# A change to a kernel

A Trainium2 kernel in raw Bass. Each change is traced through the code before it is run; then its result is given, and at the end why.

## The inputs

From the reference program:

~~~python
kernel_name = 'mk_adaln_d2_jaxref_r8_11a483'
~~~

The reference program's inputs, by name, type and shape:

~~~text
L0_attn_inputs: float32 [8, 1024, 128]
L0_attn_Wq: float32 [128, 32]
L0_attn_Wk: float32 [128, 32]
L0_attn_Wvdown: float32 [128, 32]
L0_attn_Wvup: float32 [32, 128]
L0_ffn_Wg: float32 [128, 128]
L0_ffn_bg: float32 [128]
L0_ffn_We: float32 [8, 128, 128]
L0_ffn_be: float32 [8, 128]
L0_c: float32 [8, 128]
L0_wmod: float32 [128, 768]
L1_attn_Wq: float32 [128, 128]
L1_attn_Wk: float32 [128, 128]
L1_attn_Wv: float32 [128, 128]
L1_attn_Wout: float32 [128, 128]
L1_attn_bout: float32 [128]
L1_ffn_W1: float32 [8, 512, 128]
L1_ffn_b1: float32 [8, 512]
L1_ffn_W2: float32 [8, 128, 512]
L1_ffn_b2: float32 [8, 128]
L1_c: float32 [8, 128]
L1_wmod: float32 [128, 768]
~~~

## The kernel

This version passes the check below. Parts that the changes do not touch are left out, as marked.

~~~python
import numpy as np
import concourse.bass as bass
import concourse.mybir as mybir
F32 = mybir.dt.float32
BF16 = mybir.dt.bfloat16
U32 = mybir.dt.uint32
ALU = mybir.AluOpType
ACT = mybir.ActivationFunctionType
AX = mybir.AxisListType
P = 128
B, N, C = 8, 1024, 128
T = N // P
D0 = 32
EXPERTS = 8
HEADS, DH = 16, 8
INTER = 512
KC = INTER // P
BANK = 512
HALVES = N // BANK
EPS = 1e-5
NEG = float(np.finfo(np.float32).min)
PARTS = 3
Q_PART = (0, 0, 0, 1, 1, 2)
K_PART = (0, 1, 2, 0, 1, 0)
K_MAX = 96
K_EXP = K_MAX + PARTS
GROUP = 4
GROUPS = HEADS // GROUP
SLOTS = 3
VW = DH + 1
LEAD = 3
class Semaphores:
    def __init__(self, nc, ctx):
        self.nc, self.ctx, self.made, self.value = nc, ctx, {}, {}
    def mark(self, name, by):
        if name not in self.made:
            self.made[name] = self.ctx.enter_context(self.nc.semaphore(name))
            self.value[name] = 0
        self.value[name] += by
        return name, self.value[name]
class Queue:
    def __init__(self, engine, sems):
        self.engine, self.sems, self.reached = engine, sems, {}
    def wait(self, *marks):
        for m in marks:
            if m is not None and self.reached.get(m[0], 0) < m[1]:
                self.reached[m[0]] = m[1]
                self.engine.wait_ge(self.sems.made[m[0]], m[1])
    def raises(self, instruction, signal, by):
        if signal is None:
            return None
        m = self.sems.mark(signal, by)
        instruction.then_inc(self.sems.made[signal], by)
        return m
    def do(self, issue, signal=None):
        return self.raises(issue(self.engine), signal, 1)
    def dma(self, out, in_, signal):
        return self.raises(self.engine.dma_start(out, in_), signal, 16)
class Bank:
    def __init__(self, view):
        self.view, self.free = view, None
class Ring:
    def __init__(self, banks):
        self.banks, self.at = banks, 0
    def take(self):
        self.at += 1
        return self.banks[(self.at - 1) % len(self.banks)]
def build(nc, ctx, x_in, Wq0, Wk0, Wvdown, Wvup, Wg, bg, We, be, c0, wmod0,
          Wq1, Wk1, Wv1, Wout, bout, W1, b1, W2, b2, c1, wmod1, consts, select, out):
    sems = Semaphores(nc, ctx)
    pe, act, dve, pool, sp = (Queue(e, sems) for e in (nc.tensor, nc.scalar, nc.vector, nc.gpsimd, nc.sync))
    def sb(name, shape, dt=F32):
        return ctx.enter_context(nc.sbuf_tensor(name, shape, dt))
    psum = [ctx.enter_context(nc.psum_tensor(f"psum{i}", [P, BANK], F32)) for i in range(8)]
    pv_psum = psum[0]
    pv_bank = Bank(pv_psum[:, :])
    ring = Ring([Bank(t[:, :]) for t in psum[1:]])
    def take():
        bank = ring.take()
        pe.wait(bank.free)
        return bank
    const_sb = sb("consts", [P, 2 * P + EXPERTS])
    ident, tril, iota8 = const_sb[:, 0:P], const_sb[:, P:2 * P], const_sb[:, 2 * P:]
    ident_bf = sb("ident_bf", [P, P], BF16)
# ... lines 85 to 88 left out
    wg, we = sb("wg", [C, C]), sb("we", [C, EXPERTS, C])
# ... lines 90 to 98 left out
    xn_f, hT_f = sb("xn_f", [P, T, C]), sb("hT_f", [C, N])
    st_f, mv_f, sm_f = sb("st_f", [P, T, 6]), sb("mv_f", [P, T, 2]), sb("sm_f", [P, 3, T])
    wv0b = sb("wv0b", [C, C])
    qk1_parts = [sb("q1_parts", [P, PARTS, N], BF16), sb("k1_parts", [P, PARTS, N], BF16)]
    qk0_parts = qk1_parts[0][0:2 * D0, :, :]
    rest = sb("rest", [P, N])
    q0_ops, k0_ops = qk1_parts[1][0:3 * D0, 0:2, :], sb("k0_ops", [3 * D0, 2, N], BF16)
    v0 = sb("v0", [P, T, C + 1])
    v0_later = sb("v0_later", [P, T - 1, C + 1])
# ... lines 108 to 110 left out
    mx0 = sb("mx0", [P, T])
    top8, idx8 = sb("top8", [P, T, 8]), sb("idx8", [P, T, 8], U32)
    eidx, eidx_f = sb("eidx", [P, T], U32), sb("eidx_f", [P, T])
    ngmx, gsum, gp = sb("ngmx", [P, T]), sb("gsum", [P, T]), sb("gp", [P, T])
    onehot = sb("onehot", [P, T, PARTS, EXPERTS], BF16)
    onehotT = sb("onehotT", [PARTS * EXPERTS, N], BF16)
    hm = sb("hm", [C, EXPERTS, P])
    q_ops = sb("q_ops", [P, SLOTS, GROUP, N], BF16)
    k_ops = sb("k_ops", [P, SLOTS, GROUP, N], BF16)
    v1 = [sb(f"v1_{i}", [P, T, HEADS, VW]) for i in range(2)]
    p_sb = [sb(f"p{i}", [P, N]) for i in range(4)]
    mx = [sb(f"row_max{i}", [P, GROUP * T, HALVES]) for i in range(2)]
    nm = sb("nm", [P, GROUP * T])
    nm_f, nm_r = sb("nm_f", [GROUP * T, P]), sb("nm_r", [GROUP * T, P])
    nm_parts = [sb(f"nm_parts{i}", [GROUP * T, PARTS, P], BF16) for i in range(2)]
    o_sb = sb("o_sb", [P, BANK])
    numer = [sb(f"numer{i}", [HEADS * DH, N]) for i in range(2)]
    sums = sb("sums", [HEADS * T, P])
    over_sums = sb("over_sums", [HEADS * DH, N])
    xn_b = sb("xn_b", [P, T, C])
    hT_b = sb("hT_b", [C, N])
    st_b, mv_b, sm_b = sb("st_b", [P, T, 6]), sb("mv_b", [P, T, 2]), sb("sm_b", [P, 3, T])
# ... lines 133 to 143 left out
    sums_dram = nc.dram_tensor("over_sums_rows", [HEADS, N], F32, kind="Internal").ap()
    parts_dram = nc.dram_tensor("parts", [2, 2, PARTS, P, N], BF16, kind="Internal").ap()
    def load(dst, src, signal="in_setup"):
        return sp.dma(dst, src, signal)
    x_loaded = {}
    def load_x(b, after=None):
        sp.wait(after)
        x_loaded[b] = sp.dma(xs[b % 4][:, :, :], x_in[b].rearrange("(t p) c -> p t c", p=P), f"in_x{b % 4}")
    load_x(0)
    for dst, src in ((const_sb[:, :], consts), (c_sb[:, 0, :], c0), (c_sb[:, 1, :], c1),
                     (wmod[0][:, :, :], wmod0.rearrange("k (j c) -> k j c", c=C)),
                     (wmod[1][:, :, :], wmod1.rearrange("k (j c) -> k j c", c=C)),
                     (wvd[:, :], Wvdown), (wvu[:, :], Wvup)):
        loaded = load(dst, src)
    loaded_first = loaded
    for dst, src in ((wqk0[:, 0:D0], Wq0), (wqk0[:, D0:], Wk0), (sel[:, :, :], select.rearrange("k (b p) -> k b p", p=P)),
                     (wg[:, :], Wg), (bg_rows[:, :], bg.partition_broadcast(P)),
                     (we[:, :, :], We.rearrange("e c f -> c e f")), (be_f[:, :], be),
                     (w_nat[:, 0, :], Wq1), (w_nat[:, 1, :], Wk1), (w_nat[:, 2, :], Wv1), (w_nat[:, 3, :], Wout),
                     (bout_rows[:, :], bout.partition_broadcast(P)),
                     (b1_nat[:, :], b1.rearrange("g (k o) -> (g k) o", o=P)), (b2_sb[:, :], b2)):
        loaded_rest = load(dst, src, "in_rest")
    load_x(1)
    k_zero = pool.do(lambda e: e.memset(k_ops[:, :, :, :].bitcast(F32), 0.0), "pool")
    mh_ready = dve.do(lambda e: e.memset(minus_half[:, :], -0.5), "dve")
    pv_bank.free = dve.do(lambda e: e.memset(pv_psum[:, :], 0.0), "dve")
    v0_ones = dve.do(lambda e: e.memset(v0[:, :, C:C + 1], 1.0), "dve")
    q_zero = dve.do(lambda e: e.memset(q_ops[:, :, :, :].bitcast(F32), 0.0), "dve")
    for v in v1:
        v1_ones = dve.do(lambda e, v=v: e.memset(v[:, :, :, DH:VW], 1.0), "dve")
    dve.wait(k_zero)
    k_ready = dve.do(lambda e: e.memset(k_ops[K_MAX:K_EXP, :, :, :], 1.0), "dve")
    act.wait(loaded_first)
    m = act.do(lambda e: e.activation(c_e[:, :, :], c_sb[:, :, :], ACT.Exp, scale=-1.0), "act")
    dve.wait(m)
    m = dve.do(lambda e: e.tensor_scalar(c_e[:, :, :], c_e[:, :, :], 1.0, None, ALU.add), "dve")
    dve.wait(m)
    m = dve.do(lambda e: e.reciprocal(c_e[:, :, :], c_e[:, :, :]), "dve")
    dve.wait(m)
    m = dve.do(lambda e: e.tensor_tensor(c_e[:, :, :], c_e[:, :, :], c_sb[:, :, :], op=ALU.mult), "dve")
    ident_ready = dve.do(lambda e: e.tensor_copy(ident_bf[:, :], ident), "dve")
    bank = take()
# ... lines 186 to 190 left out
    bank = take()
# ... lines 192 to 198 left out
    dve.do(lambda e, v=mod_view: e.tensor_copy(modT[:, :, 0::2, :], v[:, :, 0::2, :]), "dve")
    mod_ready = bank.free = dve.do(lambda e, v=mod_view: e.tensor_scalar(
        modT[:, :, 1::2, :], v[:, :, 1::2, :], 1.0, None, ALU.add), "dve")
    bank = take()
# ... lines 203 to 208 left out
    dve.do(lambda e, v=gate_view: e.tensor_scalar(gate_s, v, 0.0, 2.0, ALU.is_ge, ALU.mult), "dve")
# ... lines 210 to 217 left out
    bank = take()
# ... lines 219 to 221 left out
    bank = take()
# ... lines 223 to 226 left out
    act.wait(loaded_rest)
    wqk0_ready = act.do(lambda e: e.mul(wqk0[:, 0:D0], wqk0[:, 0:D0], D0 ** -0.5), "act")
    pe.wait(loaded_rest)
    bank = take()
    for j in range(4):
        m = pe.do(lambda e, j=j, v=bank.view: e.transpose(v[:, j * P:(j + 1) * P], w_nat[:, j, :], ident), "pe")
    act.wait(m)
    act.do(lambda e, v=bank.view: e.mul(wT1[:, 0:2, :], v[:, 0:2 * P].rearrange("p (j h) -> p j h", h=P), DH ** -0.25), "act")
    wT1_ready = bank.free = act.do(lambda e, v=bank.view: e.copy(
        wT1[:, 2:4, :], v[:, 2 * P:].rearrange("p (j h) -> p j h", h=P)), "act")
    bank = take()
    m = pe.do(lambda e, v=bank.view: e.transpose(v[:, 0:B * KC], b1_nat[:, :], ident[0:B * KC, 0:B * KC]), "pe")
    act.wait(m)
    b1T_ready = bank.free = act.do(lambda e, v=bank.view: e.copy(b1T[:, :], v[:, 0:B * KC]), "act")
    dve.wait(loaded_rest)
    m = dve.do(lambda e: e.tensor_copy(be_parts[:, 0, :], be_f[:, :]), "dve")
    dve.wait(m)
    m = dve.do(lambda e: e.tensor_tensor(be_r[:, :], be_f[:, :], be_parts[:, 0, :], op=ALU.subtract), "dve")
    dve.wait(m)
    m = dve.do(lambda e: e.tensor_copy(be_parts[:, 1, :], be_r[:, :]), "dve")
    dve.wait(m)
    m = dve.do(lambda e: e.tensor_tensor(be_parts[:, 2, :], be_r[:, :], be_parts[:, 1, :], op=ALU.subtract), "dve")
    sp.wait(m)
    for j in range(PARTS):
        be3_ready = sp.dma(be3[j * EXPERTS:(j + 1) * EXPERTS, :], be_parts[:, j, :], "be3")
    def normalize(src, ready, xn, xn_free, st, mv, sm):
        dve.wait(*ready)
        for t in range(T):
            m = dve.do(lambda e, t=t: e.bn_stats(st[:, t, :], src[:, t, :]), "dve")
            if t % 2:
                yield 0.25
        dve.wait(m)
        for t in range(T):
            m = dve.do(lambda e, t=t: e.bn_aggr(mv[:, t, :], st[:, t, :]), "dve")
        yield 0.25
        pool.wait(m, mh_ready)
        pool.do(lambda e: e.tensor_scalar(sm[:, 0, :], mv[:, :, 0], -1.0, 0.0, ALU.mult, ALU.add), "pool")
        m = pool.do(lambda e: e.tensor_scalar(sm[:, 1, :], mv[:, :, 1], 1.0, EPS, ALU.mult, ALU.add), "pool")
        pool.wait(m)
        m = pool.do(lambda e: e.tensor_tensor(sm[:, 2, :], sm[:, 1, :], minus_half[:, :], op=ALU.pow), "pool")
        pool.wait(m, xn_free)
        for t in range(T):
            m = pool.do(lambda e, t=t: e.tensor_scalar(
                xn[:, t, :], src[:, t, :], sm[:, 0, t:t + 1], sm[:, 2, t:t + 1], ALU.add, ALU.mult), "pool")
        for _ in range(4):
            yield 0.4
        return m
    def to_channels(xn, xn_ready, hT, hT_free, block, which, b):
        pe.wait(xn_ready, mod_ready)
        for half in range(HALVES):
            bank = take()
            for j in range(4):
                m = pe.do(lambda e, t=4 * half + j, o=bank.view[:, j * P:(j + 1) * P]: e.transpose(
                    o, xn[:, t, :], ident), "pe" if j == 3 else None)
            act.wait(m, hT_free, mod_ready)
            r = bank.free = act.do(lambda e, half=half, v=bank.view: e.activation(
                hT[:, half * BANK:(half + 1) * BANK], v, ACT.Identity,
                scale=modT[:, block, which + 1, b:b + 1], bias=modT[:, block, which, b:b + 1]), "act")
            yield 0.3
        return r, m
    state = {"hT_f": None, "xn_f": None, "rest": None, "wv0b": None, "ops0": None, "v0": None, "s0": [None, None],
             "p0T": [None, None], "onehotT": None, "hm": [None, None], "parts1": [None, None],
             "hT_b": wv0_ready, "xn_b": None, "over_sums": None, "w12": None, "qk0": None,
             "parts_read": [None, None]}
    gates_ready, qkv_ready, v1_ready, x2_ready = {}, {}, {}, {}
    gates_done, v1_done = {-3: None, -2: None, -1: None}, {-2: None, -1: None}
    numer_done, sums_done = {-2: gate_ready, -1: gate_ready}, {-1: None}
    def split_parts(parts, r, ready, rows):
        pool.wait(ready)
        m = pool.do(lambda e: e.tensor_tensor(r[0:rows, :], r[0:rows, :], parts[0:rows, 0, :], op=ALU.subtract), "pool")
        pool.wait(m)
        m = pool.do(lambda e: e.tensor_scalar(parts[0:rows, 1, :], r[0:rows, :], 1.0, 0.0, ALU.mult, ALU.add), "pool")
        pool.wait(m)
        return pool.do(lambda e: e.tensor_tensor(parts[0:rows, 2, :], r[0:rows, :], parts[0:rows, 1, :], op=ALU.subtract), "pool")
    def front(b):
        x, gate = xs[b % 4], gates[b % 3]
        bank = take()
        pe.wait(gate_ready, loaded_rest)
        m = pe.do(lambda e, v=bank.view: e.matmul(v, sel[:, b, :], gate_sb[:, :, :].rearrange("p j c -> p (j c)"),
                                                  start=True, stop=True), "pe")
        act.wait(m, gates_done[b - 3])
        gates_ready[b] = bank.free = act.do(lambda e, v=bank.view: e.copy(gate[:, :, :].rearrange("p j c -> p (j c)"), v), "act")
        pool.wait(gates_ready[b], wv0_ready, state["wv0b"])
        wv0b_ready = pool.do(lambda e: e.tensor_tensor(wv0b[:, :], wv0[:, :], gate[:, 0, :], op=ALU.mult), "pool")
        yield 0.5
        xn_ready = yield from normalize(x, [x_loaded[b]], xn_f, state["xn_f"], st_f, mv_f, sm_f)
        hT_ready, state["xn_f"] = yield from to_channels(xn_f, xn_ready, hT_f, state["hT_f"], 0, 0, b)
        for half in range(HALVES):
            cols = slice(half * BANK, (half + 1) * BANK)
            bank = take()
            pe.wait(hT_ready, wqk0_ready)
            m = pe.do(lambda e, cols=cols, v=bank.view: e.matmul(v[0:2 * D0, :], wqk0[:, :], hT_f[:, cols], start=True, stop=True), "pe")
            act.wait(m, state["qk0"], state["parts1"][0])
            act.do(lambda e, cols=cols, v=bank.view: e.copy(qk0_parts[:, 0, cols], v[0:2 * D0, :]), "act")
            act.wait(state["rest"])
            m = bank.free = act.do(lambda e, cols=cols, v=bank.view: e.copy(rest[0:2 * D0, cols], v[0:2 * D0, :]), "act")
            yield 0.5
        m = state["rest"] = split_parts(qk0_parts, rest, m, 2 * D0)
        sp.wait(m, state["ops0"], state["parts1"][1])
        lo, hi = qk0_parts[0:D0, :, :], qk0_parts[D0:2 * D0, :, :]
        for dst, src in ((q0_ops[0:D0, :, :], lo[:, 0:2, :]), (q0_ops[D0:2 * D0, 0, :], lo[:, 1, :]),
                         (q0_ops[D0:2 * D0, 1, :], lo[:, 0, :]), (q0_ops[2 * D0:, :, :], lo[:, 0:3:2, :]),
                         (k0_ops[0:D0, :, :], hi[:, 0:2, :]), (k0_ops[D0:2 * D0, :, :], hi[:, 0:2, :]),
                         (k0_ops[2 * D0:, 0, :], hi[:, 2, :]), (k0_ops[2 * D0:, 1, :], hi[:, 0, :])):
            ops0_ready = state["qk0"] = sp.dma(dst, src, "first_block_ops")
        yield 0.5
        for half in range(HALVES):
# ... lines 334 to 352 left out
        def scores(i):
            s, n = s0[i % 2], (i + 1) * P
            pool.wait(state["s0"][i % 2])
            if i < T - 1:
                marks = [pool.do(lambda e: e.memset(s[:, 0:P], NEG), "pool")]
            else:
                marks = []
            for c in range(0, n, BANK):
                w = min(BANK, n - c)
                bank = take()
                pe.wait(ops0_ready)
                for half in range(2):
                    m = pe.do(lambda e, half=half, c=c, w=w, v=bank.view: e.matmul(
                        v[:, 0:w], q0_ops[:, half, i * P:(i + 1) * P], k0_ops[:, half, c:c + w],
                        start=half == 0, stop=half == 1), "pe" if half else None)
                state["ops0"] = m
                act.wait(m, state["s0"][i % 2])
                m = bank.free = act.do(lambda e, c=c, w=w, v=bank.view: e.copy(s[:, P + c:P + c + w], v[:, 0:w]), "act")
                yield 0.3
            pool.wait(m)
            marks.append(pool.do(lambda e: e.tensor_tensor(s[:, n:n + P], s[:, n:n + P], tril, op=ALU.mult), "pool"))
            s_ready[i] = marks
        def softmax(i):
            s, n = s0[i % 2], (i + 1) * P
            dve.wait(*s_ready[i], state["rest"])
            m = dve.do(lambda e: e.tensor_scalar(rest[:, 0:n], s[:, P:P + n], 0.0, NEG, ALU.is_equal, ALU.mult), "dve")
            if n > BANK:
                yield 0.3
            dve.wait(m)
            m = dve.do(lambda e: e.tensor_tensor_reduce(
                out=s[:, P:P + n], in0=s[:, P:P + n], in1=rest[:, 0:n], scale=1.0, scalar=NEG,
                op0=ALU.add, op1=ALU.max, accum_out=mx0[:, i:i + 1]), "dve")
            state["rest"] = m
            if n > BANK:
                yield 0.3
            dve.wait(m)
            m = dve.do(lambda e: e.tensor_scalar(nm0[:, i:i + 1], mx0[:, i:i + 1], -1.0, None, ALU.mult), "dve")
            first = P if i == T - 1 else 0
            act.wait(m, *s_ready[i])
            p_ready[i] = act.do(lambda e: e.activation(s[:, first:P + n], s[:, first:P + n], ACT.Exp, bias=nm0[:, i:i + 1]), "act")
# ... lines 393 to 408 left out
        def times_v(i):
# ... lines 410 to 422 left out
            bank.free = dve.do(lambda e: e.scalar_tensor_tensor(
                x[:, i, :], o[:, 0:C], rs0[:, i:i + 1], x[:, i, :], ALU.mult, ALU.add), "dve")
            yield 0.22 * (i + 2)
            return bank.free
        for n in range(T + 3):
            if n >= 3:
                x1_ready = yield from times_v(n - 3)
            if 2 <= n < T + 2:
                yield from transpose_p(n - 2)
            if 1 <= n < T + 1:
                yield from softmax(n - 1)
            if n < T:
                yield from scores(n)
        xn_ready = yield from normalize(x, [x1_ready], xn_f, state["xn_f"], st_f, mv_f, sm_f)
        hT_ready, state["xn_f"] = yield from to_channels(xn_f, xn_ready, hT_f, state["hT_f"], 0, 2, b)
        logits = xn_f
        for half in range(HALVES):
            bank = take()
            pe.wait(hT_ready, loaded_rest)
            for j in range(4):
                t = 4 * half + j
                m = pe.do(lambda e, t=t, o=bank.view[:, j * C:(j + 1) * C]: e.matmul(
                    o, hT_f[:, t * P:(t + 1) * P], wg[:, :], start=True, stop=True), "pe" if j == 3 else None)
            dve.wait(m, state["xn_f"], loaded_rest)
            lg = bank.free = dve.do(lambda e, half=half, v=bank.view: e.tensor_tensor(
                logits[:, 4 * half:4 * half + 4, :], v.rearrange("p (t c) -> p t c", c=C),
# ... lines 449 to 482 left out
        bank = take()
        pe.wait(oh_ready, ident_ready)
        ohT = bank.view.bitcast(BF16)
        for t in range(T):
            m = pe.do(lambda e, t=t: e.transpose(ohT[0:PARTS * EXPERTS, t * P:(t + 1) * P],
                                                 onehot[:, t, :, :].rearrange("p r e -> p (r e)"), ident_bf[:, :]),
                      "pe" if t == T - 1 else None)
        act.wait(m, state["onehotT"])
        ohT_ready = bank.free = act.do(lambda e: e.copy(onehotT[:, :], ohT[0:PARTS * EXPERTS, :]), "act")
        yield 0.5
        picked = xn_f
        for t in range(T):
            for quad in range(EXPERTS // 4):
                bank = take()
                for j in range(4):
                    m = pe.do(lambda e, k=4 * quad + j, o=bank.view[:, j * P:(j + 1) * P]: e.matmul(
                        o, onehot[:, t, 0, k:k + 1].broadcast_to([P, P]), ident_bf[:, :], start=True, stop=True),
                        "pe" if j == 3 else None)
                dve.wait(m, state["hm"][quad])
                hm_ready = bank.free = dve.do(lambda e, quad=quad, t=t, v=bank.view: e.tensor_tensor(
                    hm[:, 4 * quad:4 * quad + 4, :], v.rearrange("p (k q) -> p k q", q=P),
                    hT_f[:, t * P:(t + 1) * P].unsqueeze(1).broadcast_to([C, 4, P]), op=ALU.mult), "dve")
                yield 0.35
            bank = take()
            o = bank.view[:, 0:C]
            pe.wait(ohT_ready, be3_ready)
            pe.do(lambda e, t=t: e.matmul(o, onehotT[:, t * P:(t + 1) * P], be3[:, :], start=True, stop=False))
            pe.wait(hm_ready)
            for k in range(EXPERTS):
                m = pe.do(lambda e, k=k: e.matmul(o, hm[:, k, :], we[:, k, :], start=False, stop=k == EXPERTS - 1),
                          "pe" if k % 4 == 3 else None)
                if k % 4 == 3:
                    state["hm"][k // 4] = m
            act.wait(m, gp_ready, exp_done)
            r = bank.free = act.do(lambda e, t=t: e.activation(picked[:, t, :], o, ACT.Relu, scale=gp[:, t:t + 1]), "act")
            yield 1.0
            if t % 4 == 3:
                tiles = slice(t - 3, t + 1)
                pool.wait(r)
                g = pool.do(lambda e, tiles=tiles: e.tensor_tensor(
                    picked[:, tiles, :], picked[:, tiles, :], gate[:, 1, :].unsqueeze(1).broadcast_to([P, 4, C]), op=ALU.mult), "pool")
                pool.wait(g)
                x2 = pool.do(lambda e, tiles=tiles: e.tensor_tensor(x[:, tiles, :], x[:, tiles, :], picked[:, tiles, :], op=ALU.add), "pool")
        state["hT_f"] = state["onehotT"] = m
        state["xn_f"] = x2
        yield 0.5
        xn_ready = yield from normalize(x, [x2], xn_f, state["xn_f"], st_f, mv_f, sm_f)
        x2_ready[b] = xn_ready
        hT_ready, state["xn_f"] = yield from to_channels(xn_f, xn_ready, hT_f, state["hT_f"], 1, 0, b)
        rests = (rest, xn_f[:, :, :].rearrange("p t c -> p (t c)"))
        for w, parts in enumerate(qk1_parts):
            r = rests[w]
            for half in range(HALVES):
# ... lines 536 to 538 left out
                m = pe.do(lambda e, w=w, cols=cols, v=bank.view: e.matmul(v, wT1[:, w, :], hT_f[:, cols], start=True, stop=True), "pe")
                act.wait(m, state["parts1"][w], state["ops0"] if w else state["qk0"])
                act.do(lambda e, cols=cols, v=bank.view, parts=parts: e.copy(parts[:, 0, cols], v), "act")
                act.wait(state["rest"] if w == 0 else state["xn_f"])
                m = bank.free = act.do(lambda e, cols=cols, v=bank.view, r=r: e.copy(r[:, cols], v), "act")
                yield 0.5
            m = split_parts(parts, r, m, P)
            if w == 0:
                state["rest"] = m
            else:
                state["xn_f"] = m
            sp.wait(m, state["parts_read"][b % 2])
            state["parts1"][w] = sp.dma(parts_dram[b % 2, w].rearrange("r p n -> p r n"), parts[:, :, :], f"parts{w}")
        qkv_ready[b] = list(state["parts1"])
        for half in range(HALVES):
            bank = take()
            for j in range(4):
                t = 4 * half + j
                m = pe.do(lambda e, t=t, o=bank.view[:, j * P:(j + 1) * P]: e.matmul(
                    o, hT_f[:, t * P:(t + 1) * P], wT1[:, 2, :], start=True, stop=True), "pe" if j == 3 else None)
            act.wait(m, v1_done[b - 2])
            v1_ready[b] = bank.free = act.do(lambda e, half=half, v=bank.view: e.copy(
                v1[b % 2][:, 4 * half:4 * half + 4, :, 0:DH], v.rearrange("p (t h d) -> p t h d", t=4, d=DH)), "act")
            yield 0.5
        state["hT_f"] = m
    slot_free, ops_ready, m_ready = [None] * SLOTS, {}, {}
    def load_operands(g):
        b, slot, h0 = g // GROUPS, g % SLOTS, (g % GROUPS) * GROUP
        sp.wait(*qkv_ready[b], slot_free[slot], q_zero, k_ready)
        for w, (ops, which) in enumerate(((q_ops, Q_PART), (k_ops, K_PART))):
            for r, part in enumerate(which):
                src = parts_dram[b % 2, w, part, h0 * DH:(h0 + GROUP) * DH, :].rearrange("(h d) n -> d h n", d=DH)
                ops_ready[g] = sp.dma(ops[r * DH:(r + 1) * DH, slot, :, :], src, f"operands{slot}")
        state["parts_read"][b % 2] = ops_ready[g]
    mx_free = [None, None]
    mx_ready = {}
    def maxima(pair):
        g = pair // 2
        slot = g % SLOTS
        for hh in range(2):
            h = 2 * (pair % 2) + hh
# ... lines 580 to 592 left out
    def subtract_maxima(g):
        parts, slot = nm_parts[g % 2], g % SLOTS
        dve.wait(mx_ready[g], nm_free[0])
        mx_free[g % 2] = m = dve.do(lambda e: e.tensor_reduce(nm[:, :], mx[g % 2][:, :, :], axis=AX.X, op=ALU.max, negate=True), "dve")
        yield 0.5
        bank = take()
        pe.wait(m)
        nm_free[0] = m = pe.do(lambda e: e.transpose(bank.view[0:GROUP * T, 0:P], nm[:, :], ident), "pe")
        act.wait(m, nm_parts_free[g % 2], nm_free[1])
        hi = act.do(lambda e: e.copy(parts[:, 0, :], bank.view[0:GROUP * T, 0:P]), "act")
        bank.free = m = act.do(lambda e: e.copy(nm_f[:, :], bank.view[0:GROUP * T, 0:P]), "act")
        yield 0.5
        pool.wait(m, hi)
        m = pool.do(lambda e: e.tensor_tensor(nm_r[:, :], nm_f[:, :], parts[:, 0, :], op=ALU.subtract), "pool")
        pool.wait(m)
        m = pool.do(lambda e: e.tensor_scalar(parts[:, 1, :], nm_r[:, :], 1.0, 0.0, ALU.mult, ALU.add), "pool")
        pool.wait(m)
        nm_free[1] = m = pool.do(lambda e: e.tensor_tensor(parts[:, 2, :], nm_r[:, :], parts[:, 1, :], op=ALU.subtract), "pool")
        sp.wait(m)
        for j in range(PARTS):
            dst = q_ops[K_MAX + j:K_MAX + j + 1, slot, :, :].rearrange("o h (i q) -> o (h i) q", q=P)
            m_ready[g] = nm_parts_free[g % 2] = sp.dma(dst, parts[:, j, :], f"maxima{g % 2}")
        yield 0.5
# ... lines 616 to 618 left out
    exps = {}
    def score_step(step, hh):
        pair, kb = divmod(step, T)
        g = pair // 2
        slot, h = g % SLOTS, 2 * (pair % 2) + hh
# ... lines 624 to 632 left out
        if kb == T - 1 and pair % 2 and hh:
            slot_free[slot] = m
    def value_step(step):
        pair, kb = divmod(step, T)
        b, hp = divmod(pair, HEADS // 2)
        v = v1[b % 2]
        if kb == 0:
            pe.wait(pv_bank.free, v1_ready[b], v1_ones)
        pe.wait(exps[step, 0], exps[step, 1])
        for hh in range(2):
            buf = (2 * step + hh) % 4
# ... lines 644 to 649 left out
        if kb < T - 1:
            return
        if hp == HEADS // 2 - 1:
            v1_done[b] = m
        act.wait(m, o_free[0])
        pv_bank.free = m = act.do(lambda e: e.copy(o_sb[:, :], pv_psum[:, :]), "act")
        sp.wait(m, numer_done[b - 2], sums_done[b - 1])
        for hh in range(2):
            for half in range(HALVES):
                q, r = 32 * (2 * hh + half), (2 * hp + hh) * DH
                sp.dma(numer[b % 2][r:r + DH, half * BANK:(half + 1) * BANK], o_sb[q:q + DH, :], "attention_out")
                row = (2 * hp + hh) * T + half * T // HALVES
                o_free[0] = out_ready[b] = sp.dma(sums[row:row + T // HALVES, :],
                                                  o_sb[q + DH:q + DH + 1, :].rearrange("o (i q) -> o i q", q=P), "attention_out")
    stored = {}
    def back_weights(b):
        gate = gates[b % 3]
        sp.wait(state["w12"], wT1_ready, gate_ready)
        sp.dma(w1_sb[:, :, :], W1[b].rearrange("(k o) c -> o k c", o=P), "in_w12")
        w12 = sp.dma(w2_sb[:, :], W2[b], "in_w12")
        pool.wait(gates_ready[b], wT1_ready, state["woutb"])
        pool.do(lambda e: e.tensor_tensor(woutb[:, :], wT1[:, 3, :], gate[:, 2, :], op=ALU.mult), "pool")
        wb = pool.do(lambda e: e.tensor_tensor(boutb[:, :], bout_rows[:, :], gate[:, 2, :], op=ALU.mult), "pool")
        yield 0.5
        bank = take()
        pe.wait(w12)
        for j in range(KC):
            m = pe.do(lambda e, j=j, o=bank.view[:, j * P:(j + 1) * P]: e.transpose(o, w2_sb[:, j * P:(j + 1) * P], ident),
                      "pe" if j == KC - 1 else None)
        act.wait(m, state["w12"])
        m = bank.free = act.do(lambda e, v=bank.view: e.copy(w2T[:, :, :].rearrange("p k c -> p (k c)"), v), "act")
        yield 0.5
        bank = take()
        pe.wait(m, b1T_ready)
        v = bank.view[:, 0:2 * C]
        for j in range(KC):
            pe.do(lambda e, j=j: e.matmul(v[:, 0:C], w1_sb[:, j, :], w2T[:, j, :], start=j == 0, stop=j == KC - 1))
        for j in range(KC):
            col = b1T[:, b * KC + j:b * KC + j + 1].broadcast_to([P, P])
            pe.do(lambda e, j=j, col=col: e.matmul(v[:, C:2 * C], col, w2T[:, j, :], start=j == 0, stop=False))
        state["w12"] = m = pe.do(lambda e: e.matmul(v[:, C:2 * C], sel[:, b, :], b2_sb[:, :], start=False, stop=True), "pe")
        dve.wait(m, gates_ready[b], state["wff"])
        wff_ready = bank.free = dve.do(lambda e: e.tensor_tensor(
            wff[:, :, :], v.rearrange("p (j c) -> p j c", c=C), gate[:, 3, :].unsqueeze(1).broadcast_to([P, 2, C]), op=ALU.mult), "dve")
        gates_done[b] = wff_ready
        yield 0.5
        return wb, wff_ready
    def rows(tile):
        return tile.unsqueeze(1).broadcast_to([P, T, C])
    def back(b):
        x = xs[b % 4]
        for _ in range(3):
            yield 0.5
        dve.wait(out_ready[b])
        m = dve.do(lambda e: e.reciprocal(sums[:, :], sums[:, :]), "dve")
        sp.wait(m)
        m = sums_done[b] = sp.dma(sums_dram.rearrange("h (i q) -> (h i) q", q=P), sums[:, :], "over_sums_out")
        yield 0.5
        sp.wait(m, state["over_sums"])
        spread = sp.dma(over_sums[:, :], sums_dram.unsqueeze(1).broadcast_to([HEADS, DH, N]), "over_sums_in")
        wb, wff_ready = yield from back_weights(b)
        a = numer[b % 2]
        for half in range(HALVES):
            cols = slice(half * BANK, (half + 1) * BANK)
            pool.wait(out_ready[b], spread)
            aT_ready = pool.do(lambda e: e.tensor_tensor(a[:, cols], a[:, cols], over_sums[:, cols], op=ALU.mult), "pool")
        pool.wait(wb, x2_ready[b])
        xb = pool.do(lambda e: e.tensor_tensor(x[:, :, :], x[:, :, :], rows(boutb[:, :]), op=ALU.add), "pool")
        yield 0.5
        for half in range(HALVES):
            bank = take()
            pe.wait(aT_ready, wb)
            for j in range(4):
                t = 4 * half + j
                m = pe.do(lambda e, t=t, o=bank.view[:, j * C:(j + 1) * C]: e.matmul(
                    o, a[:, t * P:(t + 1) * P], woutb[:, :], start=True, stop=True), "pe" if j == 3 else None)
            dve.wait(m, xb)
            x3 = bank.free = dve.do(lambda e, half=half, v=bank.view: e.tensor_tensor(
                x[:, 4 * half:4 * half + 4, :], v.rearrange("p (t c) -> p t c", c=C), x[:, 4 * half:4 * half + 4, :], op=ALU.add), "dve")
            yield 0.5
        numer_done[b] = state["woutb"] = m
        state["over_sums"] = aT_ready
        xn_ready = yield from normalize(x, [x3], xn_b, state["xn_b"], st_b, mv_b, sm_b)
        pool.wait(wff_ready, xn_ready)
        xb = pool.do(lambda e: e.tensor_tensor(x[:, :, :], x[:, :, :], rows(wff[:, 1, :]), op=ALU.add), "pool")
        hT_ready, state["xn_b"] = yield from to_channels(xn_b, xn_ready, hT_b, state["hT_b"], 1, 2, b)
        for half in range(HALVES):
            bank = take()
            pe.wait(hT_ready, wff_ready)
            for j in range(4):
                t = 4 * half + j
                m = pe.do(lambda e, t=t, o=bank.view[:, j * C:(j + 1) * C]: e.matmul(
                    o, hT_b[:, t * P:(t + 1) * P], wff[:, 0, :], start=True, stop=True), "pe" if j == 3 else None)
            dve.wait(m, xb)
            y = bank.free = dve.do(lambda e, half=half, v=bank.view: e.tensor_tensor(
                x[:, 4 * half:4 * half + 4, :], v.rearrange("p (t c) -> p t c", c=C), x[:, 4 * half:4 * half + 4, :], op=ALU.add), "dve")
            yield 0.5
        state["hT_b"] = state["wff"] = m
        sp.wait(y)
        stored[b] = sp.dma(out[b].rearrange("(t p) c -> p t c", p=P), x[:, :, :], f"out{b % 2}")
    state["woutb"] = state["wff"] = None
    for _ in front(0):
        pass
    load_x(2)
    done, now = {"front": 0}, [0]
    FRONT_FROM = -T * HEADS // 4
    def fronts():
        for b in range(1, B):
            while now[0] < FRONT_FROM + (b - 1) * T * HEADS // 2:
                yield 1.0
            yield from front(b)
            done["front"] = b
    def backs(b):
        yield from back(b)
        if b + 4 < B:
            load_x(b + 4, stored[b])
    beside = []
    PAIRS = B * HEADS // 2
    FRONT_COST = 55.0
    def advance(share):
        for job in list(beside):
            job[2] += job[1] * share
            while job[2] > 0:
                cost = next(job[0], None)
                if cost is None:
                    beside.remove(job)
                    break
                job[2] -= cost
    fronts_job = [fronts(), FRONT_COST / 64, 0.0]
    beside.append(fronts_job)
    load_x(3)
    max_steps = None
    for step in range(-LEAD * T, PAIRS * T + 1):
        pair, kb = divmod(step, T)
        now[0] = step
        lead = pair + LEAD
# ... lines 786 to 792 left out
        if step < 0 or step > PAIRS * T - 1:
            mains = [lambda: None] * 4
        else:
            mains = [lambda: score_step(step, 0), lambda: score_step(step, 1), lambda: None, lambda: None]
        if step > 0:
            mains[2] = lambda: value_step(step - 1)
        for n in range(4):
            if lead < PAIRS:
                next(max_steps, None)
            mains[n]()
            advance(0.25)
        if lead < PAIRS and kb == T - 1 and lead % 2:
            next(max_steps, None)
            beside.append([subtract_maxima(lead // 2), 0.5, 0.0])
        if step > 0 and step % (T * HEADS // 2) == 0:
            b = step // (T * HEADS // 2) - 1
            beside.append([backs(b), 0.5, 0.0])
    for job in list(beside):
        for _ in job[0]:
            pass
    sp.wait(*stored.values(), *state["parts1"])
NAMES = ["L0_attn_inputs", "L0_attn_Wq", "L0_attn_Wk", "L0_attn_Wvdown", "L0_attn_Wvup", "L0_ffn_Wg", "L0_ffn_bg",
         "L0_ffn_We", "L0_ffn_be", "L0_c", "L0_wmod", "L1_attn_Wq", "L1_attn_Wk", "L1_attn_Wv", "L1_attn_Wout",
         "L1_attn_bout", "L1_ffn_W1", "L1_ffn_b1", "L1_ffn_W2", "L1_ffn_b2", "L1_c", "L1_wmod"]
def kernel(**inputs):
    from contextlib import ExitStack
    import concourse.bacc as bacc
    from concourse.bass_utils import run_bass_kernel_spmd
# ... lines 821 to 825 left out
    args = [nc.dram_tensor(f"in_{n}", a.shape, mybir.dt.from_np(a.dtype), kind="ExternalInput").ap() for n, a in arrays.items()]
    out = nc.dram_tensor("out", (B, N, C), F32, kind="ExternalOutput").ap()
# ... lines 828 to 832 left out
~~~

## The check

Each version is built for the chip and then run in the instruction-level simulator with its race detector on. The run must end, and the outputs must be finite and agree with the reference within bounds. A version can fail by a data race, a semaphore race, a deadlock, NaN or inf, wrong values, a read of memory that it has not written, or a refusal by the build. The simulator fills memory that was never written with NaN and refuses most reads of bytes that still belong to an earlier tile.

## Change 1, to the kernel above

~~~diff
--- before.py
+++ after.py
@@ -69,6 +69,7 @@
           Wq1, Wk1, Wv1, Wout, bout, W1, b1, W2, b2, c1, wmod1, consts, select, out):
     sems = Semaphores(nc, ctx)
     pe, act, dve, pool, sp = (Queue(e, sems) for e in (nc.tensor, nc.scalar, nc.vector, nc.gpsimd, nc.sync))
+    engines = {"dve": dve, "pool": pool}
     def sb(name, shape, dt=F32):
         return ctx.enter_context(nc.sbuf_tensor(name, shape, dt))
     psum = [ctx.enter_context(nc.psum_tensor(f"psum{i}", [P, BANK], F32)) for i in range(8)]
@@ -114,7 +115,7 @@
     ngmx, gsum, gp = sb("ngmx", [P, T]), sb("gsum", [P, T]), sb("gp", [P, T])
     onehot = sb("onehot", [P, T, PARTS, EXPERTS], BF16)
     onehotT = sb("onehotT", [PARTS * EXPERTS, N], BF16)
-    hm = sb("hm", [C, EXPERTS, P])
+    hm = [sb(f"hm{i}", [C, EXPERTS, P]) for i in range(2)]
     q_ops = sb("q_ops", [P, SLOTS, GROUP, N], BF16)
     k_ops = sb("k_ops", [P, SLOTS, GROUP, N], BF16)
     v1 = [sb(f"v1_{i}", [P, T, HEADS, VW]) for i in range(2)]
@@ -165,14 +166,9 @@
         loaded_rest = load(dst, src, "in_rest")
     load_x(1)
     k_zero = pool.do(lambda e: e.memset(k_ops[:, :, :, :].bitcast(F32), 0.0), "pool")
+    q_zero = pool.do(lambda e: e.memset(q_ops[:, :, :, :].bitcast(F32), 0.0), "pool")
     mh_ready = dve.do(lambda e: e.memset(minus_half[:, :], -0.5), "dve")
-    pv_bank.free = dve.do(lambda e: e.memset(pv_psum[:, :], 0.0), "dve")
     v0_ones = dve.do(lambda e: e.memset(v0[:, :, C:C + 1], 1.0), "dve")
-    q_zero = dve.do(lambda e: e.memset(q_ops[:, :, :, :].bitcast(F32), 0.0), "dve")
-    for v in v1:
-        v1_ones = dve.do(lambda e, v=v: e.memset(v[:, :, :, DH:VW], 1.0), "dve")
-    dve.wait(k_zero)
-    k_ready = dve.do(lambda e: e.memset(k_ops[K_MAX:K_EXP, :, :, :], 1.0), "dve")
     act.wait(loaded_first)
     m = act.do(lambda e: e.activation(c_e[:, :, :], c_sb[:, :, :], ACT.Exp, scale=-1.0), "act")
     dve.wait(m)
@@ -238,6 +234,11 @@
     m = pe.do(lambda e, v=bank.view: e.transpose(v[:, 0:B * KC], b1_nat[:, :], ident[0:B * KC, 0:B * KC]), "pe")
     act.wait(m)
     b1T_ready = bank.free = act.do(lambda e, v=bank.view: e.copy(b1T[:, :], v[:, 0:B * KC]), "act")
+    pv_bank.free = dve.do(lambda e: e.memset(pv_psum[:, :], 0.0), "dve")
+    for v in v1:
+        v1_ones = dve.do(lambda e, v=v: e.memset(v[:, :, :, DH:VW], 1.0), "dve")
+    dve.wait(k_zero)
+    k_ready = dve.do(lambda e: e.memset(k_ops[K_MAX:K_EXP, :, :, :], 1.0), "dve")
     dve.wait(loaded_rest)
     m = dve.do(lambda e: e.tensor_copy(be_parts[:, 0, :], be_f[:, :]), "dve")
     dve.wait(m)
@@ -249,7 +250,7 @@
     sp.wait(m)
     for j in range(PARTS):
         be3_ready = sp.dma(be3[j * EXPERTS:(j + 1) * EXPERTS, :], be_parts[:, j, :], "be3")
-    def normalize(src, ready, xn, xn_free, st, mv, sm):
+    def normalize(src, ready, xn, xn_free, st, mv, sm, on="pool"):
         dve.wait(*ready)
         for t in range(T):
             m = dve.do(lambda e, t=t: e.bn_stats(st[:, t, :], src[:, t, :]), "dve")
@@ -264,11 +265,11 @@
         m = pool.do(lambda e: e.tensor_scalar(sm[:, 1, :], mv[:, :, 1], 1.0, EPS, ALU.mult, ALU.add), "pool")
         pool.wait(m)
         m = pool.do(lambda e: e.tensor_tensor(sm[:, 2, :], sm[:, 1, :], minus_half[:, :], op=ALU.pow), "pool")
-        pool.wait(m, xn_free)
+        engines[on].wait(m, xn_free)
         for t in range(T):
-            m = pool.do(lambda e, t=t: e.tensor_scalar(
-                xn[:, t, :], src[:, t, :], sm[:, 0, t:t + 1], sm[:, 2, t:t + 1], ALU.add, ALU.mult), "pool")
-        for _ in range(4):
+            m = engines[on].do(lambda e, t=t: e.tensor_scalar(
+                xn[:, t, :], src[:, t, :], sm[:, 0, t:t + 1], sm[:, 2, t:t + 1], ALU.add, ALU.mult), on)
+        for _ in range(5):
             yield 0.4
         return m
     def to_channels(xn, xn_ready, hT, hT_free, block, which, b):
@@ -291,15 +292,17 @@
     gates_ready, qkv_ready, v1_ready, x2_ready = {}, {}, {}, {}
     gates_done, v1_done = {-3: None, -2: None, -1: None}, {-2: None, -1: None}
     numer_done, sums_done = {-2: gate_ready, -1: gate_ready}, {-1: None}
-    def split_parts(parts, r, ready, rows):
-        pool.wait(ready)
-        m = pool.do(lambda e: e.tensor_tensor(r[0:rows, :], r[0:rows, :], parts[0:rows, 0, :], op=ALU.subtract), "pool")
-        pool.wait(m)
-        m = pool.do(lambda e: e.tensor_scalar(parts[0:rows, 1, :], r[0:rows, :], 1.0, 0.0, ALU.mult, ALU.add), "pool")
-        pool.wait(m)
-        return pool.do(lambda e: e.tensor_tensor(parts[0:rows, 2, :], r[0:rows, :], parts[0:rows, 1, :], op=ALU.subtract), "pool")
+    def split_parts(parts, r, ready, rows, on):
+        q = engines[on]
+        q.wait(ready)
+        m = q.do(lambda e: e.tensor_tensor(r[0:rows, :], r[0:rows, :], parts[0:rows, 0, :], op=ALU.subtract), on)
+        q.wait(m)
+        m = q.do(lambda e: e.tensor_scalar(parts[0:rows, 1, :], r[0:rows, :], 1.0, 0.0, ALU.mult, ALU.add), on)
+        q.wait(m)
+        return q.do(lambda e: e.tensor_tensor(parts[0:rows, 2, :], r[0:rows, :], parts[0:rows, 1, :], op=ALU.subtract), on)
     def front(b):
         x, gate = xs[b % 4], gates[b % 3]
+        on = "dve" if b == 0 else "pool"
         bank = take()
         pe.wait(gate_ready, loaded_rest)
         m = pe.do(lambda e, v=bank.view: e.matmul(v, sel[:, b, :], gate_sb[:, :, :].rearrange("p j c -> p (j c)"),
@@ -309,7 +312,7 @@
         pool.wait(gates_ready[b], wv0_ready, state["wv0b"])
         wv0b_ready = pool.do(lambda e: e.tensor_tensor(wv0b[:, :], wv0[:, :], gate[:, 0, :], op=ALU.mult), "pool")
         yield 0.5
-        xn_ready = yield from normalize(x, [x_loaded[b]], xn_f, state["xn_f"], st_f, mv_f, sm_f)
+        xn_ready = yield from normalize(x, [x_loaded[b]], xn_f, state["xn_f"], st_f, mv_f, sm_f, on)
         hT_ready, state["xn_f"] = yield from to_channels(xn_f, xn_ready, hT_f, state["hT_f"], 0, 0, b)
         for half in range(HALVES):
             cols = slice(half * BANK, (half + 1) * BANK)
@@ -321,7 +324,7 @@
             act.wait(state["rest"])
             m = bank.free = act.do(lambda e, cols=cols, v=bank.view: e.copy(rest[0:2 * D0, cols], v[0:2 * D0, :]), "act")
             yield 0.5
-        m = state["rest"] = split_parts(qk0_parts, rest, m, 2 * D0)
+        m = state["rest"] = split_parts(qk0_parts, rest, m, 2 * D0, on)
         sp.wait(m, state["ops0"], state["parts1"][1])
         lo, hi = qk0_parts[0:D0, :, :], qk0_parts[D0:2 * D0, :, :]
         for dst, src in ((q0_ops[0:D0, :, :], lo[:, 0:2, :]), (q0_ops[D0:2 * D0, 0, :], lo[:, 1, :]),
@@ -433,7 +436,7 @@
                 yield from softmax(n - 1)
             if n < T:
                 yield from scores(n)
-        xn_ready = yield from normalize(x, [x1_ready], xn_f, state["xn_f"], st_f, mv_f, sm_f)
+        xn_ready = yield from normalize(x, [x1_ready], xn_f, state["xn_f"], st_f, mv_f, sm_f, on)
         hT_ready, state["xn_f"] = yield from to_channels(xn_f, xn_ready, hT_f, state["hT_f"], 0, 2, b)
         logits = xn_f
         for half in range(HALVES):
@@ -491,28 +494,32 @@
         ohT_ready = bank.free = act.do(lambda e: e.copy(onehotT[:, :], ohT[0:PARTS * EXPERTS, :]), "act")
         yield 0.5
         picked = xn_f
-        for t in range(T):
+        hm_ready = {}
+        def mask(t):
             for quad in range(EXPERTS // 4):
                 bank = take()
                 for j in range(4):
                     m = pe.do(lambda e, k=4 * quad + j, o=bank.view[:, j * P:(j + 1) * P]: e.matmul(
                         o, onehot[:, t, 0, k:k + 1].broadcast_to([P, P]), ident_bf[:, :], start=True, stop=True),
                         "pe" if j == 3 else None)
-                dve.wait(m, state["hm"][quad])
-                hm_ready = bank.free = dve.do(lambda e, quad=quad, t=t, v=bank.view: e.tensor_tensor(
-                    hm[:, 4 * quad:4 * quad + 4, :], v.rearrange("p (k q) -> p k q", q=P),
+                dve.wait(m, state["hm"][t % 2])
+                hm_ready[t, quad] = bank.free = dve.do(lambda e, quad=quad, v=bank.view: e.tensor_tensor(
+                    hm[t % 2][:, 4 * quad:4 * quad + 4, :], v.rearrange("p (k q) -> p k q", q=P),
                     hT_f[:, t * P:(t + 1) * P].unsqueeze(1).broadcast_to([C, 4, P]), op=ALU.mult), "dve")
                 yield 0.35
+        yield from mask(0)
+        for t in range(T):
+            if t < T - 1:
+                yield from mask(t + 1)
             bank = take()
             o = bank.view[:, 0:C]
             pe.wait(ohT_ready, be3_ready)
             pe.do(lambda e, t=t: e.matmul(o, onehotT[:, t * P:(t + 1) * P], be3[:, :], start=True, stop=False))
-            pe.wait(hm_ready)
             for k in range(EXPERTS):
-                m = pe.do(lambda e, k=k: e.matmul(o, hm[:, k, :], we[:, k, :], start=False, stop=k == EXPERTS - 1),
-                          "pe" if k % 4 == 3 else None)
-                if k % 4 == 3:
-                    state["hm"][k // 4] = m
+                pe.wait(hm_ready[t, k // 4])
+                m = pe.do(lambda e, k=k, t=t: e.matmul(o, hm[t % 2][:, k, :], we[:, k, :], start=False, stop=k == EXPERTS - 1),
+                          "pe" if k == EXPERTS - 1 else None)
+            state["hm"][t % 2] = m
             act.wait(m, gp_ready, exp_done)
             r = bank.free = act.do(lambda e, t=t: e.activation(picked[:, t, :], o, ACT.Relu, scale=gp[:, t:t + 1]), "act")
             yield 1.0
@@ -526,7 +533,7 @@
         state["hT_f"] = state["onehotT"] = m
         state["xn_f"] = x2
         yield 0.5
-        xn_ready = yield from normalize(x, [x2], xn_f, state["xn_f"], st_f, mv_f, sm_f)
+        xn_ready = yield from normalize(x, [x2], xn_f, state["xn_f"], st_f, mv_f, sm_f, on)
         x2_ready[b] = xn_ready
         hT_ready, state["xn_f"] = yield from to_channels(xn_f, xn_ready, hT_f, state["hT_f"], 1, 0, b)
         rests = (rest, xn_f[:, :, :].rearrange("p t c -> p (t c)"))
@@ -542,7 +549,7 @@
                 act.wait(state["rest"] if w == 0 else state["xn_f"])
                 m = bank.free = act.do(lambda e, cols=cols, v=bank.view, r=r: e.copy(r[:, cols], v), "act")
                 yield 0.5
-            m = split_parts(parts, r, m, P)
+            m = split_parts(parts, r, m, P, on)
             if w == 0:
                 state["rest"] = m
             else:
@@ -564,8 +571,9 @@
     slot_free, ops_ready, m_ready = [None] * SLOTS, {}, {}
     def load_operands(g):
         b, slot, h0 = g // GROUPS, g % SLOTS, (g % GROUPS) * GROUP
-        sp.wait(*qkv_ready[b], slot_free[slot], q_zero, k_ready)
+        sp.wait(slot_free[slot], q_zero, k_ready)
         for w, (ops, which) in enumerate(((q_ops, Q_PART), (k_ops, K_PART))):
+            sp.wait(qkv_ready[b][w])
             for r, part in enumerate(which):
                 src = parts_dram[b % 2, w, part, h0 * DH:(h0 + GROUP) * DH, :].rearrange("(h d) n -> d h n", d=DH)
                 ops_ready[g] = sp.dma(ops[r * DH:(r + 1) * DH, slot, :, :], src, f"operands{slot}")
@@ -661,12 +669,14 @@
                 row = (2 * hp + hh) * T + half * T // HALVES
                 o_free[0] = out_ready[b] = sp.dma(sums[row:row + T // HALVES, :],
                                                   o_sb[q + DH:q + DH + 1, :].rearrange("o (i q) -> o i q", q=P), "attention_out")
-    stored = {}
+    stored, weights = {}, {}
     def back_weights(b):
         gate = gates[b % 3]
         sp.wait(state["w12"], wT1_ready, gate_ready)
         sp.dma(w1_sb[:, :, :], W1[b].rearrange("(k o) c -> o k c", o=P), "in_w12")
         w12 = sp.dma(w2_sb[:, :], W2[b], "in_w12")
+        for _ in range(3):
+            yield 0.5
         pool.wait(gates_ready[b], wT1_ready, state["woutb"])
         pool.do(lambda e: e.tensor_tensor(woutb[:, :], wT1[:, 3, :], gate[:, 2, :], op=ALU.mult), "pool")
         wb = pool.do(lambda e: e.tensor_tensor(boutb[:, :], bout_rows[:, :], gate[:, 2, :], op=ALU.mult), "pool")
@@ -692,8 +702,8 @@
         wff_ready = bank.free = dve.do(lambda e: e.tensor_tensor(
             wff[:, :, :], v.rearrange("p (j c) -> p j c", c=C), gate[:, 3, :].unsqueeze(1).broadcast_to([P, 2, C]), op=ALU.mult), "dve")
         gates_done[b] = wff_ready
-        yield 0.5
-        return wb, wff_ready
+        weights[b] = wb, wff_ready
+        yield 0.5
     def rows(tile):
         return tile.unsqueeze(1).broadcast_to([P, T, C])
     def back(b):
@@ -707,7 +717,7 @@
         yield 0.5
         sp.wait(m, state["over_sums"])
         spread = sp.dma(over_sums[:, :], sums_dram.unsqueeze(1).broadcast_to([HEADS, DH, N]), "over_sums_in")
-        wb, wff_ready = yield from back_weights(b)
+        wb, wff_ready = weights[b]
         a = numer[b % 2]
         for half in range(HALVES):
             cols = slice(half * BANK, (half + 1) * BANK)
@@ -729,7 +739,7 @@
             yield 0.5
         numer_done[b] = state["woutb"] = m
         state["over_sums"] = aT_ready
-        xn_ready = yield from normalize(x, [x3], xn_b, state["xn_b"], st_b, mv_b, sm_b)
+        xn_ready = yield from normalize(x, [x3], xn_b, state["xn_b"], st_b, mv_b, sm_b, "dve" if b == B - 1 else "pool")
         pool.wait(wff_ready, xn_ready)
         xb = pool.do(lambda e: e.tensor_tensor(x[:, :, :], x[:, :, :], rows(wff[:, 1, :]), op=ALU.add), "pool")
         hT_ready, state["xn_b"] = yield from to_channels(xn_b, xn_ready, hT_b, state["hT_b"], 1, 2, b)
@@ -765,10 +775,12 @@
             load_x(b + 4, stored[b])
     beside = []
     PAIRS = B * HEADS // 2
-    FRONT_COST = 55.0
+    FRONT_COST = 57.0
+    FAST = 1.5
+    WEIGHTS_AT = 44
     def advance(share):
         for job in list(beside):
-            job[2] += job[1] * share
+            job[2] += job[1] * share * (FAST if now[0] < 0 else 1)
             while job[2] > 0:
                 cost = next(job[0], None)
                 if cost is None:
@@ -804,6 +816,8 @@
         if lead < PAIRS and kb == T - 1 and lead % 2:
             next(max_steps, None)
             beside.append([subtract_maxima(lead // 2), 0.5, 0.0])
+        if step > 0 and step % (T * HEADS // 2) == WEIGHTS_AT:
+            beside.append([back_weights(step // (T * HEADS // 2)), 0.4, 0.0])
         if step > 0 and step % (T * HEADS // 2) == 0:
             b = step // (T * HEADS // 2) - 1
             beside.append([backs(b), 0.5, 0.0])
~~~

### Trace

1. The diff, in order.
 - `engines` dict: names for two existing queues.
 - `hm`: one `[C, EXPERTS, P]` buffer becomes two, 4096 B per partition more.
 - Setup memsets: `q_zero` moves from `dve` to `pool`; `pv_psum`, `v1` ones and `k_ready` move later on `dve`.
 - `normalize`: the `xn` pass goes to `engines[on]`; 5 yields instead of 4.
 - `split_parts`: three instructions on `on`; `front(0)` uses `"dve"`.
 - Expert loop: `mask(t)` fills `hm[t % 2]` one trip ahead; `state["hm"]` is indexed by `t % 2`.
 - `load_operands`: the wait on `qkv_ready[b]` is split by `w`.
 - `back_weights`: becomes its own job at step 44 of each 64, handing over through `weights`; three more yields.
 - `back(B - 1)`: normalizes on `dve`.
 - Pacing: `FRONT_COST` 57, `FAST` 1.5 while `now[0] < 0`, `WEIGHTS_AT` 44.

2. Memsets. Does anything use the bytes before their new writer? `q_ops` is filled by DMAs behind `sp.wait(slot_free[slot], q_zero, k_ready)`; `q_zero` is now a "pool" mark, raised by the pool queue, so the wait names the right counter. The `K_MAX` rows of `q_ops` are DMA'd in `subtract_maxima`, on the same `sp` queue after those waits. `k_ready` keeps `dve.wait(k_zero)`. `pv_bank.free` and `v1_ones` are bound before `front(0)` and read in `pe.wait(pv_bank.free, v1_ready[b], v1_ones)`. The memset of bank 0 meets no other PSUM use there, since the ring holds `psum[1:]`. A pool memset with an F32 bitcast to SBUF is the form `k_zero` has; GpSimd is barred only from PSUM, and these are SBUF bytes.

3. `normalize` on `dve`. Who writes `sm` before the read? Pool writes rows 0, 1, 2; the third mark is `m`, and `engines[on].wait(m, xn_free)` makes `dve` wait for that count, which needs the earlier increments too. `[P,1]` F32 scalars with add and mult are ordinary VectorE operands. The transposes do `pe.wait(xn_ready, mod_ready)`, now on the "dve" counter.
 Could the next `normalize` overwrite `sm` while DVE reads it? Pool first waits the mark of the last `bn_aggr`, which counts above the eight `xn` marks on "dve". Closed by `pool.wait(m, mh_ready)`.

4. The `xn_f` handovers in `front(0)`: first `xn_free` is None; second is the PE transpose mark; third is `x2` from pool, which DVE waits. `act` then copies into `rests[1]` behind `state["xn_f"]`, the PE mark. `front(1)` normalizes on pool with `xn_free` equal to the last DVE `split_parts` mark. Every crossing has a wait.

5. `x`. `x2_ready[0]` is now a "dve" mark; `back(0)` does `pool.wait(wb, x2_ready[b])` before writing `x`, so the DVE reads are done. `times_v` writes `x` on `dve`, behind the reads on that queue, and reaches it through PE marks descending from `xn_ready`. In `back(7)`, `pool.wait(wff_ready, xn_ready)` precedes the pool write of `x`, and `xn_ready` is the DVE mark. Closed.

6. `split_parts` on `dve`. `q.wait(ready)` takes the last `act` copy, which counts above the `parts[:, 0]` copy. Each dependent DVE instruction has `q.wait(m)` between, which matters because the Trainium skill's Vector engine page says the drain does not make a same-engine read-after-write safe. The outputs are bf16 in SBUF. Old readers of parts 1 and 2 are DMAs; `act.wait(state["qk0"], ...)` and `state["parts1"][w]` come before `ready`. `sp.wait(m, ...)` covers the new producer. `state["rest"]` is waited by `act` and `dve` by its own counter name.

7. `hm`, by hand.
 - `mask(0)`: waits None, fills `hm[0]`, marks (0,0) and (0,1).
 - t=0: `mask(1)` fills `hm[1]`; PE waits (0,0) at k=0 and (0,1) at k=4; the k=7 mark goes to `state["hm"][0]`.
 - t=1: `mask(2)` waits `state["hm"][0]`, the t=0 product, before overwriting `hm[0]`.
 - t=4: `mask(5)` waits the t=3 product on slot 1.
 - t=7: no mask; product from `hm[1]`.
 The next batch finds t=6 in slot 0 and t=7 in slot 1. A wait on an unissued mark? Each awaited product is issued one trip earlier, so none.
 `state["hT_f"] = m` is the t=7 product. DVE also reads `hT_f` in `mask`; PE waited those DVE marks, so overwriting `hT_f` follows them.

8. PSUM. Does a bank stay taken across a yield, with `bank.free` stale? In `mask`, `bank.free` is bound before `yield 0.35`; the product takes its own bank after `mask(t + 1)` returns and frees it before `yield 1.0`. The group `start=True` … `stop=k == EXPERTS - 1` has no yield or foreign matmul inside. Clean.

9. `load_operands`. Reads of `parts_dram[b % 2, 0]` follow the "parts0" mark, those of `[b % 2, 1]` the "parts1" mark. `list(state["parts1"])` is ordered by `w`, so the index matches.

10. `back_weights(b)` against `back(b - 1)`. It enters at step 64b+44, and `back(b - 1)` at 64b. Is `back(b - 1)` wholly issued by then? Its yields: 1.5 + 0.5 + 0.5 + 1.0 + (1.0 + 0.25 + 2.0) + 0.6 + 1.0 = 8.35, at 0.5 a step about 17 steps. So `state["woutb"]` and `state["wff"]` hold its marks. So... `state["woutb"]` orders pool's write of `woutb`; `boutb` is read and written by pool, whose `pool.wait(m, mh_ready)` in the `normalize` of `back(b - 1)` follows DVE work that waited that read's `xb`; `wff` is written by DVE, which waited `xb` at its last `y`, covering pool's read of `wff[:, 1, :]`. `w1_sb`, `w2_sb` and `w2T` wait `state["w12"]`.

11. Is `weights[b]` bound in time? Before the assignment the yields sum to 2.5, at 0.4 a step about 7 steps: near 64b+51, before step 64b+64. For b=7: 492 to about 499, with `backs(7)` at 512. Step 44 gives b=0 with all state None.

12. Gates. `front(b + 3)` reads `gates_done[b]` and begins no earlier than -32 + 64(b+2) = 64b+96; it was set near 64b+51. Pool's reads of `gate[:, 2, :]` are not in `wff_ready`, but `back(b)` ends near 64b+81, and its `act` work in `to_channels` follows PE work that waited `wb`. Ordered before the overwrite.

13. Pacing. `front` costs 1.2 more for three normalizes; rate 57 and `FAST` go the other way. `front(2)` cannot start before step 32. Whether a late front is forced lies in lines 786 to 792, left out. For b ≥ 4 `x` is loaded after `stored[b - 4]`, issued near 64(b-4)+81, before `front(b)` at 64b-96.

14. Space grows by 4096 B; several allocations are left out, so the total cannot be formed. Other uses of `hm` in left-out lines cannot be seen; every printed one is updated.

15. Weighing. No printed line leaves a crossing unordered. The riskiest new access is the early rewrite of `wff` and `woutb`, closed by step 10's count and `dve.wait(m, gates_ready[b], state["wff"])`. The residue is the unformed SBUF total. The forecast is a pass.

Verdict before the run: it passes the check (chance of passing: 84 in 100).

### Result

The version passed the check.

## Why change 1 passed

A near version failed with a data race:

~~~text
RaceCondition: Serialization hazard (Pool instruction with Q7 core 0 writing SBUF partitions 96-111 then Pool instruction with Q7 core 6 writing SBUF partitions 96-111): the earlier instruction is Pool instruction #7 and engine Pool is only synchronized with Pool instructions through #6 when the current instruction issues; two Q7 cores both reading, or both writing, the same 16 SBUF partitions at the same time can corrupt data and hang the Pool engine (seen on trn2 hardware). Make the Pool engine wait for the earlier instruction's completion before it issues the current one.
Earlier instruction:
[cut]
~~~

From that version to this one:

~~~diff
--- before.py
+++ after.py
@@ -166,4 +166,6 @@
         loaded_rest = load(dst, src, "in_rest")
     load_x(1)
+    k_zero = pool.do(lambda e: e.memset(k_ops[:, :, :, :].bitcast(F32), 0.0), "pool")
+    q_zero = pool.do(lambda e: e.memset(q_ops[:, :, :, :].bitcast(F32), 0.0), "pool")
     mh_ready = dve.do(lambda e: e.memset(minus_half[:, :], -0.5), "dve")
     v0_ones = dve.do(lambda e: e.memset(v0[:, :, C:C + 1], 1.0), "dve")
@@ -236,8 +238,6 @@
     for v in v1:
         v1_ones = dve.do(lambda e, v=v: e.memset(v[:, :, :, DH:VW], 1.0), "dve")
-    q_zero = pool.do(lambda e: e.memset(q_ops[:, :, :, :].bitcast(F32), 0.0), "pool")
-    k_zero = pool.do(lambda e: e.memset(k_ops[:, :, :, :].bitcast(F32), 0.0), "pool")
-    pool.wait(k_zero)
-    k_ready = pool.do(lambda e: e.memset(k_ops[K_MAX:K_EXP, :, :, :], 1.0), "pool")
+    dve.wait(k_zero)
+    k_ready = dve.do(lambda e: e.memset(k_ops[K_MAX:K_EXP, :, :, :], 1.0), "dve")
     dve.wait(loaded_rest)
     m = dve.do(lambda e: e.tensor_copy(be_parts[:, 0, :], be_f[:, :]), "dve")
~~~

The easiest break is which engine issues the ones-memset of `k_ops[K_MAX:K_EXP, :, :, :]`. Its operand covers partitions 96 to 98. In the passing version `k_ready = dve.do(...)` after `dve.wait(k_zero)` keeps it off the Pool queue; the wait also orders it behind the Pool zero-fill of the same bytes.

The near version issued it as `k_ready = pool.do(...)`. Q7 cores are counted from the operand's start partition, so core 0 writes the group 96-111. In a later Pool instruction starting at partition 0, core 6 writes that same group. The message reports exactly cores 0 and 6 on 96-111, with Pool synchronized only through #6 and the earlier write being #7. So #7 is that memset: it is the only printed Pool operand that starts at partition 96, and it follows `pool.wait(k_zero)`, which matches the synchronization through #6. The later one is likely the `wv0b` multiply in `front(0)`, whose `pool.wait(gates_ready[b], wv0_ready, state["wv0b"])` does not name `k_ready`. The message is cut before it names the pair.

The deciding rule comes from the message. The Trainium skill's GPSIMD page supports the background: consecutive Pool instructions are no barrier between cores. In the passing version `k_zero` and `q_zero` start at partition 0 over 128 partitions, and the other printed Pool operands also start at partition 0, some over fewer partitions, so each core keeps its own group. The chip run of either version: not run.

The trace in hindsight. The forecast was right. Step 2 decided the memsets: it quoted the retained `dve.wait(k_zero)`, which closes the data order. For the change of engine it tested the counter of `q_zero`, the operand form and PSUM access ("GpSimd is barred only from PSUM") and left the core-to-partition map untested, the rule the near version broke.

Step 6 has two false lines. One is "Old readers of parts 1 and 2 are DMAs": `q0_ops` is `qk1_parts[1][0:3 * D0, 0:2, :]`, so the PE score matmuls also read part 1 of the k parts, and `m` in the `act.wait` before `ready`, a later "pe" mark than `state["ops0"]`, is what orders them. The other is "The outputs are bf16 in SBUF". The first subtract writes `r`, which is `rest` or `xn_f`, both F32; only parts 1 and 2 are bf16. The conclusion stands.

The recounts hold: 8.35 and about 17 steps, 2.5 and about 7 steps, 492, 64b+96, 64b+81, 4096 B.

Steps 13 and 14 left open the pacing in left-out lines, the SBUF total and unseen uses of `hm`; the pass settles all three for the check.

To carry over. When a memset or other instruction moves to or from the Pool queue, check its operand's start partition: if it differs from that of other Pool instructions, different Q7 cores can touch the same 16 partitions, and where both read or both write them, a wait that covers the earlier one's completion or an explicit drain is needed.
